# A change to a kernel

A Trainium2 kernel in raw Bass. Each change is traced through the code before it is run; then its result is given, and at the end why.

## The inputs

From the reference program:

~~~python
kernel_name = 'mk_decoder_postln_d2_seqx_r4_8726a9'
~~~

The reference program's inputs, by name, type and shape:

~~~text
x: float32 [4, 512, 256]
ctx_768: float32 [4, 64, 192]
mask_BxS2_bk0: bool [4, 64]
mask_BxS_bf1: bool [4, 512]
mask_BxS2_bf1: bool [4, 64]
L0_attn_W_qkv: float32 [256, 768]
L0_attn_b_qkv: float32 [768]
L0_attn_W_out: float32 [256, 256]
L0_attn_b_out: float32 [256]
L0_xattn_ln_x_g: float32 [192]
L0_xattn_ln_x_b: float32 [192]
L0_xattn_ln_l_g: float32 [256]
L0_xattn_ln_l_b: float32 [256]
L0_xattn_qn_g: float32 [64]
L0_xattn_kn_g: float32 [64]
L0_xattn_Wq: float32 [256, 256]
L0_xattn_Wkv: float32 [512, 192]
L0_xattn_Wlkv: float32 [512, 256]
L0_xattn_Wo: float32 [256, 256]
L0_xattn_bo: float32 [256]
L0_ffn_Wr: float32 [256, 8]
L0_ffn_W1: float32 [8, 256, 1024]
L0_ffn_W2: float32 [8, 1024, 256]
L1_attn_Wq: float32 [256, 1024]
L1_attn_Wk: float32 [256, 1024]
L1_attn_Wv: float32 [256, 1024]
L1_attn_pre_proj: float32 [16, 16]
L1_attn_post_proj: float32 [16, 16]
L1_attn_mem_k: float32 [16, 16, 64]
L1_attn_mem_v: float32 [16, 16, 64]
L1_attn_Wo: float32 [1024, 256]
L1_attn_bo: float32 [256]
L1_xattn_Wq: float32 [256, 128]
L1_xattn_Wk: float32 [192, 128]
L1_xattn_Wv: float32 [192, 256]
L1_xattn_W_film_in: float32 [256, 512]
L1_xattn_b_film_in: float32 [512]
L1_xattn_W_film_out: float32 [256, 512]
L1_xattn_b_film_out: float32 [512]
L1_xattn_g_norm_in: float32 [256]
L1_xattn_b_norm_in: float32 [256]
L1_xattn_g_norm_out: float32 [256]
L1_xattn_b_norm_out: float32 [256]
L1_xattn_g_ffn: float32 [256]
L1_xattn_b_ffn: float32 [256]
L1_xattn_W1: float32 [256, 1024]
L1_xattn_b1: float32 [1024]
L1_xattn_W2: float32 [1024, 256]
L1_xattn_b2: float32 [256]
L1_xattn_log_dt: float32 [256]
L1_xattn_A_re: float32 [256, 64]
L1_xattn_A_im: float32 [256, 64]
L1_xattn_C_re: float32 [256, 64]
L1_xattn_C_im: float32 [256, 64]
L1_xattn_D_skip: float32 [256]
L1_xattn_mod_gate: float32 []
L1_ffn_router_w: float32 [256, 64]
L1_ffn_router_b: float32 [64]
L1_ffn_w1: float32 [64, 256, 64]
L1_ffn_b1: float32 [64, 64]
L1_ffn_w2: float32 [64, 64, 256]
L1_ffn_b2: float32 [64, 256]
L1_ffn_sw1: float32 [2, 256, 512]
L1_ffn_sb1: float32 [2, 512]
L1_ffn_sw2: float32 [2, 512, 256]
L1_ffn_sb2: float32 [2, 256]
~~~

## The kernel

This version passes the check below. Parts that the changes do not touch are left out, as marked.

~~~python
from contextlib import ExitStack
import numpy as np
import concourse.bass as bass
from concourse import mybir
F32 = mybir.dt.float32
I32 = mybir.dt.int32
U8 = mybir.dt.uint8
ACT = mybir.ActivationFunctionType
ALU = mybir.AluOpType
AX = mybir.AxisListType
P = 128
B, S, D = 4, 512, 256
# ... lines 13 to 18 stand in the diff
        self.nc, self.dram = nc, dram
# ... lines 20 to 32 stand in the diff
    def ps(name, shape):
        return ctx.enter_context(nc.psum_tensor(f"{tag}_{name}", shape, F32))
    def sem(name):
        return ctx.enter_context(nc.semaphore(f"{tag}_{name}"))
    return sb, ps, sem
def turn_semaphores(nc, ctx, tag):
    taken = []
    def sem(name):
        taken.append(ctx.enter_context(nc.semaphore(f"{tag}_{name}")))
        return taken[-1]
# ... lines 43 to 47 left out
def recycle(nc):
    free = sorted(nc.released_uncleared_semaphores)
# ... lines 50 to 56 left out
def load_inputs(nc, G):
    with ExitStack() as ctx:
        sb, ps, sem = buffers(nc, ctx, "ld")
        loaded = sem("loaded")
        with nc.Block() as block:
            @block.sync
            def _(sp):
                sp.dma_start(G.ident[:], G.dram["c_ident"]).then_inc(loaded, 16)
                for b in range(B):
                    sp.dma_start(G.x[:, b * NT:(b + 1) * NT, :],
                                 G.dram["x"][b].rearrange("(t p) d -> p t d", p=P)).then_inc(loaded, 16)
                sp.wait_ge(loaded, 16 * (B + 1))
def chain(eng, sem):
    count = [0]
    def step(ins):
        count[0] += 1
        ins.then_inc(sem, 1)
        eng.wait_ge(sem, count[0])
    return step
def norm_stage(nc, G, tag, add=True, norm=True, turn=True, store=None, src=None, dst=None, gain=None):
    src = G.x if src is None else src
    dst = G.x if dst is None else dst
    with ExitStack() as ctx:
        sb, ps, sem = buffers(nc, ctx, tag)
        stats = sb("stats", [P, TT, 6])
        mv = G.mv
        std = sb("std", [P, TT])
        rstd = sb("rstd", [P, TT])
        gb = sb("gb", [P, 2, KD])
        pT = [ps(f"pT{i}", [P, NT, P]) for i in range(2)]
        moments_ready, std_ready, x_ready = sem("moments_ready"), sem("std_ready"), sem("x_ready")
        turned, copied, dve_steps, stored = sem("turned"), sem("copied"), sem("dve_steps"), sem("stored")
        loaded = sem("loaded")
# ... lines 90 to 93 left out
                def _(sp):
                    with nc.allow_non_contiguous_dma(reason="a gain's features onto partitions"):
                        for i, v in enumerate(gain):
                            sp.dma_start(gb[:, i, :], v.rearrange("(k p) -> p k", p=P)).then_inc(loaded, 16)
# ... lines 98 to 151 left out
                def _(sp):
                    for b in range(B):
                        sp.wait_ge(x_ready, sums + (b + 1) * NT)
                        sp.dma_start(store[b].rearrange("(t p) d -> p t d", p=P),
                                     dst[:, b * NT:(b + 1) * NT, :]).then_inc(stored, 16)
                    sp.wait_ge(stored, 16 * B)
# ... lines 158 to 161 left out
        sb, ps, sem = buffers(nc, ctx, "a0")
# ... lines 163 to 166 left out
        ones = sb("ones", [1, P])
# ... lines 168 to 178 left out
        py = [ps(f"py{i}", [P, D]) for i in range(2)]
        loaded = sem("loaded")
# ... lines 181 to 183 left out
        turned, cT_ready, y_full, y_done, dve_steps = sem("turned"), sem("cT_ready"), sem("y_full"), sem("y_done"), sem("dve_steps")
        one = sem("one")
# ... lines 186 to 188 left out
            def _(sp):
                sp.dma_start(w[:], d["L0_attn_W_qkv"].rearrange("(k p) n -> p k n", p=P)).then_inc(loaded, 16)
                sp.dma_start(bias[:], d["L0_attn_b_qkv"].rearrange("(a n) -> a n", a=1)).then_inc(loaded, 16)
                sp.dma_start(wo[:], d["L0_attn_W_out"].rearrange("(k p) n -> p k n", p=P)).then_inc(loaded, 16)
                sp.dma_start(bo[:], d["L0_attn_b_out"].rearrange("(a n) -> a n", a=1)).then_inc(loaded, 16)
# ... lines 194 to 206 left out
                def turn(i):
                    pe.wait_ge(cx_ready, i + 1)
                    if i >= 2:
                        pe.wait_ge(cT_ready, i - 1)
                    for k in range(KD):
                        ins = pe.transpose(pc[i % 2][:, k, :], cx[:, i % 2, k * P:(k + 1) * P], G.ident[:])
                    ins.then_inc(turned, 1)
# ... lines 214 to 333 left out
C, DC = 64, 192
PC = DC // 2
def context_stage(nc, G):
    with ExitStack() as ctx:
        sb, ps, sem = buffers(nc, ctx, "cx")
        raw = sb("raw", [C, B, DC])
        nrm = sb("nrm", [C, B, DC])
        stats = sb("stats", [C, B, 6])
        mv = sb("mv", [C, B, 2])
        std = sb("std", [C, B])
        gb = sb("gb", [PC, 2, 2])
        pT = [ps(f"pT{i}", [PC, 2, B, C]) for i in range(2)]
        loaded, moments, rooted, normed, turned, dve_steps = (
            sem("loaded"), sem("moments"), sem("rooted"), sem("normed"), sem("turned"), sem("dve_steps"))
# ... lines 348 to 350 left out
            def _(sp):
                sp.dma_start(raw[:], d["ctx_768"].rearrange("b c d -> c b d")).then_inc(loaded, 16)
                with nc.allow_non_contiguous_dma(reason="a gain's features onto partitions"):
                    sp.dma_start(gb[:, 0, :], d["L0_xattn_ln_x_g"].rearrange("(k p) -> p k", p=PC)).then_inc(loaded, 16)
                    sp.dma_start(gb[:, 1, :], d["L0_xattn_ln_x_b"].rearrange("(k p) -> p k", p=PC)).then_inc(loaded, 16)
# ... lines 356 to 373 left out
            def _(act):
                act.wait_ge(moments, 1)
                act.activation(std[:], std[:], ACT.Sqrt).then_inc(rooted, 1)
                act.wait_ge(turned, 1)
                act.copy(G.ctxT[:], pT[0][:].rearrange("p k b c -> p k (b c)"))
                act.wait_ge(turned, 2)
                for k in range(2):
                    act.activation(G.ctxnT[:, k, :], pT[1][:, k].rearrange("p b c -> p (b c)"), ACT.Identity,
                                   bias=gb[:, 1, k:k + 1], scale=gb[:, 0, k:k + 1])
            @block.tensor
            def _(pe):
                pe.wait_ge(loaded, 48)
                for i, src in enumerate((raw, nrm)):
                    if i == 1:
                        pe.wait_ge(normed, 1)
                    for k in range(2):
                        for b in range(B):
                            ins = pe.transpose(pT[i][:, k, b, :], src[:, b, k * PC:(k + 1) * PC], G.ident[0:C, 0:C])
                    ins.then_inc(turned, 1)
# ... lines 393 to 397 left out
        sbo, _, _ = buffers(nc, outer, "x0o")
# ... lines 399 to 406 left out
        sb, ps, sem = buffers(nc, ctx, "xp")
# ... lines 408 to 417 left out
        pT = [ps(f"pT{i}", [P, 4, P]) for i in range(3)]
        loaded, gained = sem("loaded"), sem("gained")
        qk_full, v_full, squared, summed = sem("qk_full"), sem("v_full"), sem("squared"), sem("summed")
        rooted, scaled, turned, stored, v_stored, dve_steps = (
            sem("rooted"), sem("scaled"), sem("turned"), sem("stored"), sem("v_stored"), sem("dve_steps"))
        d = G.dram
        N = TT + B
# ... lines 425 to 466 left out
                def turn(i):
                    n, h0 = part(i)
                    pe.wait_ge(scaled, i + 1)
                    if i >= 3:
                        pe.wait_ge(stored, i - 2)
                    for c in range(h0 // 2, 4):
                        ins = pe.transpose(pT[i % 3][:, c, 0:n],
                                           qk[0:n, i % 2, 2 * c:2 * c + 2, :].rearrange("p h c -> p (h c)"),
                                           G.ident[0:n, 0:n])
                    ins.then_inc(turned, 1)
# ... lines 477 to 494 left out
                def root(i):
                    n, h0 = part(i)
                    act.wait_ge(summed, i + 1)
                    if i >= 2:
                        act.wait_ge(scaled, i - 1)
                    act.activation(rms[0:n, i % 2, h0:], ss[0:n, i % 2, h0:], ACT.Sqrt, scale=1.0 / DX
                                   ).then_inc(rooted, 1)
# ... lines 502 to 552 left out
def cross_attend(nc, G, qT, kT, v, vc):
    with ExitStack() as ctx:
        sb, ps, sem = buffers(nc, ctx, "xa")
# ... lines 556 to 559 left out
        pick = sb("pick", [P, P])
# ... lines 561 to 567 left out
        pT = [ps(f"pT{i}", [P, NT, P]) for i in range(2)]
        misc = ps("misc", [P, 512])
        pC, py = misc[0:C, 0:2 * P].rearrange("p (a q) -> p a q", a=2), misc[:, D:2 * D]
        pO = ps("pO", [P, S])
        loaded, hidden, scored, maxed, exped = sem("loaded"), sem("hidden"), sem("scored"), sem("maxed"), sem("exped")
        normed, turned, pcopied, o_full, o_read = (
            sem("normed"), sem("turned"), sem("pcopied"), sem("o_full"), sem("o_read"))
        y_full, y_done, dve_steps = sem("y_full"), sem("y_done"), sem("dve_steps")
        d = G.dram
        PAIRS = B * HX2
        STEPS = PAIRS * NT
# ... lines 579 to 585 left out
        with nc.Block() as block:
            @block.sync
            def _(sp):
                sp.dma_start(wo[:], d["L0_xattn_WoT"].rearrange("(k p) n -> p k n", p=P)).then_inc(loaded, 16)
                sp.dma_start(bo[:], d["L0_xattn_bo"].partition_broadcast(P)).then_inc(loaded, 16)
                sp.dma_start(mask[:], d["mask_BxS2_bk0"].rearrange("b c -> (b c)").partition_broadcast(P)
                             ).then_inc(loaded, 16)
                sp.dma_start(pick[:], d["c_pick"]).then_inc(loaded, 16)
# ... lines 594 to 663 left out
            def _(act):
                def exps(s):
                    for a in range(2):
# ... lines 667 to 669 left out
                        act.activation(probs[:, s % 2, a, :], sc[a][:, 0:KEYS], ACT.Exp, bias=negmax[:, s % 2, a:a + 1],
                                       scale=1.0, accum_out=den[:, s % 2, a:a + 1]).then_inc(exped, 1)
                def copies(s):
                    p, t = s // NT, s % NT
                    if t == 0 and p >= 2:
                        act.wait_ge(o_full, p - 1)
                    cols = slice(t * P, (t + 1) * P)
                    for a in range(2):
                        act.wait_ge(turned, 3 * s + a + 1)
                        act.copy(pT_sb[:, p % 2, a, :, cols], pT[a][:]).then_inc(pcopied, 1)
                    act.wait_ge(turned, 3 * s + 3)
                    act.copy(pC_sb[:, p % 2, :, cols], pC).then_inc(pcopied, 1)
# ... lines 682 to 695 left out
            def _(dve):
# ... lines 697 to 700 left out
                dve.tensor_scalar(hide[:], hide[:], 1.0, 1e30, ALU.subtract, ALU.mult).then_inc(hidden, 1)
# ... lines 702 to 714 left out
                for s in range(-1, STEPS + 2 * NT):
                    if 0 <= s < STEPS:
                        normalise(s)
                    if out_of(s):
                        b, t = out_of(s)
                        dve.wait_ge(y_full, b * NT + t + 1)
                        dve.tensor_tensor(G.branch[:, b * NT + t, :], py, bo[:], ALU.add).then_inc(y_done, 1)
# ... lines 722 to 725 left out
        G.ctxnT = ctx.enter_context(nc.sbuf_tensor("ctxnT", [PC, 2, B * C], F32))
        context_stage(nc, G)
        l0_cross_body(nc, G)
def l0_cross_body(nc, G):
    norm_stage(nc, G, "nl", add=False, dst=G.branch,
               gain=(G.dram["L0_xattn_ln_l_g"], G.dram["L0_xattn_ln_l_b"]))
    l0_cross_attention(nc, G)
def cleared_attention(nc, G):
# ... lines 734 to 754 stand in the diff
TWO_PI = 6.283185
CHUNKS = 8
CW = D // CHUNKS
class ConvolutionKernel:
    def __init__(self, nc, G, ctx):
        sb, ps, sem = buffers(nc, ctx, "sk")
        self.nc, self.G = nc, G
# ... lines 762 to 767 left out
        self.whole = sb("whole", [P, CW, LO + 2 * HI])
        self.grow = sb("grow", [P, CW, LO + HI])
        self.V = sb("V", [P, D, LO])
        self.U = G.branch[:].rearrange("p t d -> p (t d)").rearrange("p (d n) -> p d n", n=HI)
        angle, whole, grow = (x[:].rearrange("p c n -> p (c n)") for x in (self.angle, self.whole, self.grow))
# ... lines 773 to 775 left out
        self.loaded, self.dve_steps = sem("loaded"), sem("dve_steps")
        self.exp_in, self.exp_out = sem("exp_in"), sem("exp_out")
        self.sin_in, self.sin_out = sem("sin_in"), sem("sin_out")
        self.steps = [0]
    def load(self, sp):
        d = self.G.dram
        for n, to in self.par.items():
# ... lines 783 to 790 left out
    def step(self, dve, ins):
        self.steps[0] += 1
        ins.then_inc(self.dve_steps, 1)
        dve.wait_ge(self.dve_steps, self.steps[0])
# ... lines 795 to 808 left out
        def step(ins):
            self.step(dve, ins)
# ... lines 811 to 856 left out
    def column(self, x, n, c):
        return x[:, c * CW:(c + 1) * CW].unsqueeze(2).to_broadcast([P, CW, n])
    def row(self, x, n):
# ... lines 860 to 865 stand in the diff
            dve.tensor_tensor(grow[:, :, 0:LO], self.column(self.ar, LO, c), self.row(self.low, LO), mult)
            dve.tensor_tensor(grow[:, :, LO:LO + HI], self.column(self.ar, HI, c), self.row(self.high, HI), mult
                              ).then_inc(self.exp_in, 1)
            dve.tensor_tensor(angle[:, :, self.LOW], self.column(self.tau, LO, c), self.row(self.low, LO), mult)
# ... lines 870 to 876 left out
        elif k == 2:
            self.step(dve, dve.tensor_scalar(whole[:], angle[:], MAGIC, MAGIC, ALU.add, ALU.subtract))
            dve.tensor_tensor(angle[:], angle[:], whole[:], ALU.subtract).then_inc(self.sin_in, 1)
# ... lines 880 to 893 left out
    def waves(self, act, c):
        act.wait_ge(self.sin_in, c + 2)
        act.activation(self.angle[:], self.angle[:], ACT.Sin, scale=TWO_PI).then_inc(self.sin_out, 1)
E0, F0 = 8, 1024
TOP0 = 2
class RoutedTokens:
    def __init__(self, sb, w1_loaded):
        self.gates = sb("gates", [P, TOP0, TT])
        self.slot = sb("slot", [P, TOP0, TT], I32)
        self.expert = sb("expert", [1, SLOTS], I32)
        self.w1 = sb("w1", [P, E0, KD, F0])
        self.w1_loaded = w1_loaded
def l0_route(nc, G, R, K):
# ... lines 907 to 912 stand in the diff
        place = sb("place", [1, SLOTS])
        lg = sb("lg", [P, TT, E0])
# ... lines 915 to 917 left out
        eq = sb("eq", [P, TT, E0, E0])
        chosen = sb("chosen", [P, TT, E0])
        PAD = TT // 2
        run = [sb(f"run{i}", [P, PAD + TT, E0]) for i in range(2)]
# ... lines 922 to 925 left out
        slot = sb("slot", [P, TOP0, TT])
# ... lines 927 to 931 left out
        loaded, full, shifted, exped, dve_steps = sem("loaded"), sem("full"), sem("shifted"), sem("exped"), sem("dve_steps")
        padded, counted, ranked = sem("padded"), sem("counted"), sem("ranked")
        d = G.dram
# ... lines 935 to 940 stand in the diff
                sp.dma_start(place[:], d["c_place"].rearrange("(a n) -> a n", a=1)).then_inc(loaded, 16)
                K.load(sp)
                for e_ in range(E0):
                    sp.dma_start(R.w1[:, e_], d["L0_ffn_W1"][e_].rearrange("(k p) f -> p k f", p=P)
                                 ).then_inc(R.w1_loaded, 16)
            @block.gpsimd
            def _(pool):
                pool.memset(ones[:], 1.0).then_inc(padded, 1)
                for x in run:
                    pool.memset(x[:, 0:PAD, :], 0.0).then_inc(padded, 1)
                for x in tiles:
# ... lines 952 to 958 stand in the diff
                                        start=(k == 0), stop=(k == KD - 1))
# ... lines 960 to 966 left out
                pe.matmul(out, ones[:], runs[:, (PAD - 1) * E0:(PAD + TT - 1) * E0], start=False, stop=True
                          ).then_inc(counted, 1)
            @block.scalar
# ... lines 970 to 981 stand in the diff
                                  ).then_inc(shifted, 1)
                dve.wait_ge(shifted, 1)
                this, other = lg[:].unsqueeze(3).to_broadcast(four), lg[:].unsqueeze(2).to_broadcast(four)
# ... lines 985 to 1024 left out
                step(dve.tensor_scalar(expert[:], expert[:], float(E0 - 1), None, ALU.min))
                dve.tensor_copy(R.expert[:], expert[:])
                for n in range(TOP0):
# ... lines 1028 to 1034 stand in the diff
    with ExitStack() as outer:
# ... lines 1036 to 1062 stand in the diff
        FT = F0 // P
        HF = FT // 2
        w2 = sb("w2", [P, 2, FT, D])
        xs = sb("xs", [P, 3, D])
        xsT = sb("xsT", [P, 2, KD, P])
        ys = sb("ys", [P, 3, D])
        flat = G.xT[:].rearrange("p k n -> p (k n)")
        h = [flat[:, i * F0:(i + 1) * F0] for i in range(2)]
        hT = [flat[:, (2 + i) * F0:(3 + i) * F0].rearrange("p (f q) -> p f q", f=FT) for i in range(2)]
        px = ps("px", [P, KD, P])
# ... lines 1073 to 1081 stand in the diff
            @block.sync
            def _(sp):
# ... lines 1084 to 1102 stand in the diff
                    if j + 3 < SLOTS:
# ... lines 1104 to 1112 stand in the diff
                def turn_rows(j):
                    pe.wait_ge(xs_loaded[j % 3], 16 * (j // 3 + 1))
                    if j >= 1:
                        pe.wait_ge(x_ready, j)
# ... lines 1117 to 1119 left out
                def hidden(j):
                    e = pe.value_load(R.expert[0:1, j:j + 1], min_val=0, max_val=E0 - 1)
                    pe.wait_ge(x_ready, j + 1)
# ... lines 1123 to 1138 left out
                def out(j):
                    pe.wait_ge(w2_loaded[j % 2], 16 * (j // 2 + 1))
                    if j >= 2:
                        pe.wait_ge(y_done, j - 1)
                    for f in range(FT):
                        if f % HF == 0:
                            pe.wait_ge(hT_ready, 2 * j + f // HF + 1)
# ... lines 1146 to 1151 stand in the diff
                for j in range(SLOTS):
                    turn_hidden(j)
# ... lines 1154 to 1159 stand in the diff
            def _(act):
                def rows(j):
                    act.wait_ge(x_turned, j + 1)
                    if j >= 2:
                        act.wait_ge(h_full, 2 * (j - 1))
                    act.copy(xsT[:, j % 2], px[:]).then_inc(x_ready, 1)
# ... lines 1166 to 1170 left out
                        act.activation(h[j % 2][:, half * 512:half * 512 + 512], ph[half][:], ACT.Relu).then_inc(h_done, 1)
                def result(j):
# ... lines 1173 to 1179 stand in the diff
                for j in range(SLOTS):
                    if j + 1 < SLOTS:
# ... lines 1182 to 1191 left out
            def _(dve):
                for j in range(SLOTS):
                    if j >= 2:
                        dve.wait_ge(y_full, j - 1)
# ... lines 1196 to 1201 stand in the diff
INNER1 = H1 * DH1
MEM = 16
# ... lines 1204 to 1267 left out
        sb, ps, sem = buffers(nc, ctx, "a1")
# ... lines 1269 to 1271 left out
        ones = sb("ones", [1, P])
        bo = sb("bo", [1, D])
        cut = sb("cut", [P, R8])
# ... lines 1275 to 1283 left out
        stage = sb("stage", [P, 2, 2 * KEYS1])
        rows = sb("rows", [P, 4, KEYS1])
# ... lines 1286 to 1299 left out
        loaded, mk_loaded, w_loaded, wk_loaded = sem("loaded"), sem("mk_loaded"), sem("w_loaded"), sem("wk_loaded")
# ... lines 1301 to 1307 left out
        dve_steps, found, compared, masked, inverted = (
            sem("dve_steps"), sem("found"), sem("compared"), sem("masked"), sem("inverted"))
        d = G.dram
        scale = DH1 ** -0.5
# ... lines 1312 to 1351 left out
                def keep(u):
                    _, n, j = u
                    b, i = l1_group(n)
                    wd = MEM + (i + 1) * P
                    x = first_unit[u]
                    sp.wait_ge(sc_read, fills_to(u))
                    sp.dma_start(G.l1_scores[b][i].rearrange("q (j a) w -> j q (a w)", a=2)[j],
                                 stage[:, x % 2, 0:2 * wd]).then_inc(stage_out[x % 2], 16)
# ... lines 1360 to 1771 left out
HV, DV = 4, 32
TOPV = 32
FR = 512
FT = FR // P
UNITS = TT // 2
def l1_modulated(nc, G):
    with ExitStack() as ctx:
        sb, ps, sem = buffers(nc, ctx, "lm")
# ... lines 1780 to 1784 left out
        keep = sb("keep", [P, TT])
        hide = sb("hide", [1, B, HV, C])
        ones = sb("ones", [1, P])
# ... lines 1788 to 1798 left out
        root = sb("root", [P, TT])
# ... lines 1800 to 1802 left out
        gate = sb("gate", [P, 1])
        skip = sb("skip", [P, D])
        dft = sb("dft", [P, NT, 2 * FR])
# ... lines 1806 to 1815 left out
        pf = [ps(f"pf{i}", [P, 512]) for i in range(2)]
# ... lines 1817 to 1819 left out
        hidden, spread_ready, rooted, again_ready = (
            sem("hidden"), sem("spread_ready"), sem("rooted"), sem("again_ready"))
        cleared, lone, bias_row = sem("cleared"), sem("lone"), sem("bias_row")
# ... lines 1823 to 1827 left out
        skipped, o_full, o_read, dve_steps = sem("skipped"), sem("o_full"), sem("o_read"), sem("dve_steps")
        d = G.dram
        scale = DV ** -0.5
# ... lines 1831 to 1840 left out
        with nc.Block() as block:
# ... lines 1842 to 2101 left out
            def _(dve):
# ... lines 2103 to 2107 left out
                def step(ins):
                    dve.wait_ge(dve_steps, mark(ins))
# ... lines 2110 to 2177 left out
                dve.tensor_scalar(again[:], again[:], EPS, None, ALU.add).then_inc(spread_ready, 1)
                dve.memset(ones[:], 1.0).then_inc(hidden, 1)
                dve.wait_ge(rooted, 1)
                dve.reciprocal(again[:], root[:]).then_inc(again_ready, 1)
# ... lines 2182 to 2209 left out
                for m in range(FT):
                    product(B - 1, m)
                for j in range(NT):
# ... lines 2213 to 2283 stand in the diff
def constants():
    query = np.arange(P)[:, None] // H1
    key = np.arange(R8)[None, :]
    turns = (np.arange(S)[:, None] * (2 * np.arange(FR)[None, :] + 1) % (4 * FR)) / (4 * FR)
    dft = np.concatenate([np.cos(2 * np.pi * turns), -np.sin(2 * np.pi * turns)], 1)
    real = (np.arange(P) < NS)[:, None]
    phase = np.where(real, 0.25, 0.0).astype(np.float32)
# ... lines 2291 to 2297 stand in the diff
            "c_inv": (dft.T / FR).astype(np.float32).copy(),
            "c_cut8": np.where(key > query, HIDE, 0).astype(np.float32)}
PAIRS, SHARED = E1 // 2, ES * FS // P
ITEMS = SHARED + PAIRS
FK = 4 * D // P
def l1_tail(nc, G, store):
    with ExitStack() as ctx:
        sb, ps, sem = buffers(nc, ctx, "tl")
# ... lines 2306 to 2311 left out
        stats = sb("stats", [P, TT, 6])
        mv = sb("mv", [P, TT, 2])
        std = sb("std", [P, TT])
        rstd = sb("rstd", [P, TT])
# ... lines 2316 to 2331 left out
        gate = sb("gate", [P, 4, S])
# ... lines 2333 to 2335 left out
        py = [ps(f"py{i}", [P, S]) for i in range(NT)]
        pT = [ps(f"pT{i}", [P, S]) for i in range(2)]
        mlp_in, expert_in, w2_in = sem("mlp_in"), sem("expert_in"), [sem(f"w2_in{i}") for i in range(2)]
        gain_in, small_in = sem("gain_in"), sem("small_in")
        moments, rooted, h_ready, x_ready = sem("moments"), sem("rooted"), sem("h_ready"), sem("x_ready")
        t_full, act_read, dve_read = sem("t_full"), sem("act_read"), sem("dve_read")
        h_full, h_done, y_full, y_read = sem("h_full"), sem("h_done"), sem("y_full"), sem("y_read")
        biased, shifted, exped, weighed = sem("biased"), sem("shifted"), sem("exped"), sem("weighed")
        cw_ready, kept, gate_in, ready, used = (
            sem("cw_ready"), sem("kept"), [sem(f"gate_in{i}") for i in range(4)], sem("ready"), sem("used"))
        ones, dve_steps, stored = sem("ones"), sem("dve_steps"), sem("stored")
# ... lines 2347 to 2365 left out
        with nc.Block() as block:
# ... lines 2367 to 2395 left out
                def keep(b):
                    sp.wait_ge(cw_ready, b + 1)
                    sp.dma_start(G.l1_gates[b], cw[0:E1, b * S:(b + 1) * S]).then_inc(kept, 16)
# ... lines 2399 to 2421 left out
            def _(pool):
                pool.memset(cw[E1:, :], 1.0).then_inc(ones, 1)
                pool.wait_ge(ones, 1)
                pool.wait_ge(small_in, 16 * 9)
                for b in range(B):
                    pool.wait_ge(h_ready, NT * (b + 1))
                    x = G.branch[:, tiles(b), :]
                    pool.tensor_tensor(x, x, bm2[:].unsqueeze(1).to_broadcast([P, NT, D]), ALU.add).then_inc(biased, 1)
# ... lines 2430 to 2553 left out
                def root(kind, b):
                    at = ROOTS.index((kind, b))
                    r = slice(NT, TT) if (kind, b) == ("nf", 1) else tiles(b)
                    act.wait_ge(moments, at + 1)
                    act.activation(std[:, r], rstd[:, r], ACT.Sqrt).then_inc(rooted, 1)
# ... lines 2559 to 2629 left out
            def _(dve):
# ... lines 2631 to 2701 left out
                def weighted(x):
# ... lines 2703 to 2707 left out
                    dve.tensor_tensor(hT[:, r % 3, :], act_out[:, x % 3, :], gate[:, r % 4, :], ALU.mult).then_inc(ready, 1)
# ... lines 2709 to 2742 left out
                normal_x("out", B - 1)
def build(nc, dram, out):
# ... lines 2745 to 2752 stand in the diff
        load_inputs(nc, G)
        norm_stage(nc, G, "n0", add=False, norm=False)
# ... lines 2755 to 2761 stand in the diff
def kernel(**inputs):
    import concourse.bacc as bacc
    from concourse.bass_utils import run_bass_kernel_spmd
    nc = bacc.Bacc("TRN2", target_bir_lowering=False, num_devices=1)
    arrays, dram = {}, {}
# ... lines 2767 to 2776 left out
    for name, a in (given | constants()).items():
        a = a.reshape(1) if a.ndim == 0 else a
        arrays[f"in_{name}"] = a
        dram[name] = nc.dram_tensor(f"in_{name}", a.shape, U8 if a.dtype == np.bool_ else mybir.dt.from_np(a.dtype), kind="ExternalInput").ap()
# ... lines 2781 to 2784 left out
~~~

## The check

Each version is built for the chip and then run in the instruction-level simulator with its race detector on. The run must end, and the outputs must be finite and agree with the reference within bounds. A version can fail by a data race, a semaphore race, a deadlock, NaN or inf, wrong values, a read of memory that it has not written, or a refusal by the build. The simulator fills memory that was never written with NaN and refuses most reads of bytes that still belong to an earlier tile.

## Change 1, to the kernel above

~~~diff
--- before.py
+++ after.py
@@ -13,6 +13,7 @@
 NT = S // P
 TT = B * NT
 KD = D // P
+ROW = D + 2
 EPS = 1e-5
 class Shared:
     def __init__(self, nc, ctx, dram):
@@ -20,13 +21,15 @@
         def sb(name, shape):
             return ctx.enter_context(nc.sbuf_tensor(name, shape, F32))
         self.x = sb("x", [P, TT, D])
-        self.branch = sb("branch", [P, TT, D])
+        room = sb("branch", [P, TT * ROW])
+        self.branch = room[:, 0:TT * D].rearrange("p (t d) -> p t d", t=TT)
+        self.packed = room[:].rearrange("p (t w) -> p t w", t=TT)
         self.xT = sb("xT", [P, KD, B * S])
         self.ident = sb("ident", [P, P])
         self.mv = sb("mv", [P, TT, 2])
         self.ctxT = ctx.enter_context(nc.sbuf_tensor("ctxT", [PC, 2, B * C], F32))
-        self.scattered = ctx.enter_context(nc.semaphore("scattered"))
-        self.fetched = [ctx.enter_context(nc.semaphore(f"fetched{b}")) for b in range(B)]
+        self.scattered = [ctx.enter_context(nc.semaphore(f"scattered{i}")) for i in range(B + 1)]
+        self.returned = [ctx.enter_context(nc.semaphore(f"returned{i}")) for i in range(3)]
 def buffers(nc, ctx, tag):
     def sb(name, shape, dt=F32):
         return ctx.enter_context(nc.sbuf_tensor(f"{tag}_{name}", shape, dt))
@@ -734,21 +737,26 @@
     with ExitStack() as ctx:
         sb, ps, sem = buffers(nc, ctx, "z0")
         blank = sb("blank", [P, D])
-        blanked, cleared = sem("blanked"), sem("cleared")
+        none = sb("none", [P, SLOTS, 2])
+        blanked, filled, cleared = sem("blanked"), sem("filled"), sem("cleared")
         with nc.Block() as block:
             @block.gpsimd
             def _(pool):
                 pool.memset(blank[:], 0.0).then_inc(blanked, 1)
             @block.sync
             def _(sp):
+                by_place = G.sorted_x.rearrange("(j p) w -> p j w", p=P)
+                sp.dma_start(none[:], G.dram["c_none"]).then_inc(filled, 16)
                 sp.wait_ge(blanked, 1)
-                sp.dma_start(G.sorted_x.rearrange("(j p) d -> p j d", p=P),
-                             blank[:].unsqueeze(1).to_broadcast([P, SLOTS, D])).then_inc(cleared, 16)
+                sp.dma_start(by_place[:, :, 0:D], blank[:].unsqueeze(1).to_broadcast([P, SLOTS, D])).then_inc(cleared, 16)
+                sp.wait_ge(filled, 16)
+                with nc.allow_non_contiguous_dma(reason="place and gate of a row without a token"):
+                    sp.dma_start(by_place[:, :, D:ROW], none[:]).then_inc(cleared, 16)
         l0_attention(nc, G)
         with nc.Block() as block:
             @block.sync
             def _(sp):
-                sp.wait_ge(cleared, 16)
+                sp.wait_ge(cleared, 32)
 NS = 64
 LO, HI = 32, 16
 MAGIC = 1.5 * 2 ** 23
@@ -860,6 +868,7 @@
         return x[:].unsqueeze(1).to_broadcast([P, CW, n])
     LOW, COS, SIN = slice(0, LO), slice(LO, LO + HI), slice(LO + HI, LO + 2 * HI)
     PIECES = 4
+    STEPS = 7
     def piece(self, dve, c, k):
         angle, whole, grow, mult = self.angle, self.whole, self.grow, ALU.mult
         if k == 0:
@@ -907,6 +916,7 @@
     with ExitStack() as ctx:
         sb, ps, sem = buffers(nc, ctx, "r0")
         wr = sb("wr", [P, KD, E0])
+        rows = sb("rows", [P, TT])
         below = sb("below", [P, E0, E0])
         before = sb("before", [P, P])
         ones = sb("ones", [P, P])
@@ -935,6 +945,7 @@
         with nc.Block() as block:
             @block.sync
             def _(sp):
+                sp.dma_start(rows[:], d["c_rows"]).then_inc(loaded, 16)
                 sp.dma_start(wr[:], d["L0_ffn_Wr"].rearrange("(k p) n -> p k n", p=P)).then_inc(loaded, 16)
                 sp.dma_start(below[:], d["c_below"].partition_broadcast(P)).then_inc(loaded, 16)
                 sp.dma_start(before[:], d["c_before"]).then_inc(loaded, 16)
@@ -952,7 +963,7 @@
                     pool.memset(x[:, 0:E0 // 2], 0.0).then_inc(padded, 1)
             @block.tensor
             def _(pe):
-                pe.wait_ge(loaded, 64)
+                pe.wait_ge(loaded, 80)
                 for t in range(TT):
                     for k in range(KD):
                         ins = pe.matmul(pl[:, t, :], G.xT[:, k, t * P:(t + 1) * P], wr[:, k, :],
@@ -970,12 +981,14 @@
             def _(act):
                 act.wait_ge(shifted, 1)
                 act.activation(e[:], lg[:], ACT.Exp).then_inc(exped, 1)
+                for t in range(TT):
+                    act.copy(G.packed[:, t, 0:D], G.x[:, t, :])
             @block.vector
             def _(dve):
                 step = chain(dve, dve_steps)
                 four = [P, TT, E0, E0]
                 all_ = [P, TT, E0]
-                dve.wait_ge(loaded, 64)
+                dve.wait_ge(loaded, 80)
                 dve.wait_ge(full, 1)
                 step(dve.reduce_max(top[:], pl[:], AX.X))
                 dve.tensor_tensor(lg[:], pl[:], top[:].unsqueeze(2).to_broadcast(all_), ALU.subtract
@@ -1028,7 +1041,10 @@
                     ins = dve.tensor_tensor(eq[:, :, n, :], eq[:, :, n, :], e[:], ALU.mult)
                 step(ins)
                 for n in range(TOP0):
-                    dve.reduce_sum(R.gates[:, n, :], eq[:, :, n, :], AX.X)
+                    ins = dve.reduce_sum(R.gates[:, n, :], eq[:, :, n, :], AX.X)
+                step(ins)
+                dve.tensor_copy(G.packed[:, :, D], rows[:])
+                dve.tensor_copy(G.packed[:, :, D + 1], R.gates[:, 0, :])
 SLOTS = TOP0 * TT + E0 - 1
 FAR = 65536.0
 def l0_ffn(nc, G):
@@ -1036,27 +1052,36 @@
         sb = buffers(nc, outer, "f0o")[0]
         R = RoutedTokens(sb, outer.enter_context(nc.semaphore("f0o_w1_loaded")))
         K = ConvolutionKernel(nc, G, outer)
+        K.taps = sb("taps", [P, NT, D])
         l0_route(nc, G, R, K)
         l0_sort(nc, G, R, K)
         l0_experts(nc, G, R, K)
-        l0_combine(nc, G, R, K)
+        l0_combine_and_norm(nc, G, R, K)
 def l0_sort(nc, G, R, K):
     with ExitStack() as ctx:
         sb, ps, sem = buffers(nc, ctx, "s0")
+        second = sem("second")
         with nc.Block() as block:
             @block.gpsimd
             def _(pool):
-                for t in range(TT):
-                    for n in range(TOP0):
+                for n in range(TOP0):
+                    for t in range(TT):
+                        if n:
+                            pool.wait_ge(second, t // NT + 1)
                         pool.indirect_dma_start(G.sorted_x, bass.IndirectOffsetOnAxis(ap=R.slot[:, n, t:t + 1], axis=0),
-                                                G.x[:, t, :], None).then_inc(G.scattered, 16)
-                pool.wait_ge(G.scattered, 16 * TOP0 * TT)
+                                                G.packed[:, t, :], None).then_inc(G.scattered[t // NT if n == 0 else B], 16)
+                pool.wait_ge(G.scattered[B], 16 * TT)
             @block.scalar
             def _(act):
                 K.coefficients_act(act)
             @block.vector
             def _(dve):
                 K.coefficients_dve(dve)
+                for b in range(B):
+                    r = slice(b * NT, (b + 1) * NT)
+                    dve.wait_ge(G.scattered[b], 16 * NT)
+                    dve.tensor_scalar(G.packed[:, r, D], G.packed[:, r, D], float(TT * P), None, ALU.add)
+                    dve.tensor_copy(G.packed[:, r, D + 1], R.gates[:, 1, r]).then_inc(second, 1)
 def l0_experts(nc, G, R, K):
     with ExitStack() as ctx:
         sb, ps, sem = buffers(nc, ctx, "f0")
@@ -1073,9 +1098,15 @@
         ph = [ps(f"ph{i}", [P, 512]) for i in range(2)]
         pT = [ps(f"pT{i}", [P, HF, P]) for i in range(2)]
         py = [ps(f"py{i}", [P, D]) for i in range(2)]
+        pk = ps("pk", [LO, CW, HI])
+        tapped, taps_read = sem("tapped"), sem("taps_read")
+        made = K.steps[0]
         xs_loaded = [sem(f"xs_loaded{i}") for i in range(3)]
         w2_loaded = [sem(f"w2_loaded{i}") for i in range(2)]
-        y_stored = [sem(f"y_stored{i}") for i in range(3)]
+        meta = sb("meta", [P, SLOTS, 2])
+        place = sb("place", [P, SLOTS], I32)
+        meta_in, placed = sem("meta_in"), sem("placed")
+        y_stored = G.returned
         x_turned, x_ready, h_full, h_done = sem("x_turned"), sem("x_ready"), sem("h_full"), sem("h_done")
         h_turned, hT_ready, y_full, y_done = sem("h_turned"), sem("hT_ready"), sem("y_full"), sem("y_done")
         with nc.Block() as block:
@@ -1084,19 +1115,18 @@
                 def rows(j):
                     if j >= 3:
                         sp.wait_ge(x_turned, j - 2)
-                    sp.dma_start(xs[:, j % 3, :], G.sorted_x[j * P:(j + 1) * P, :]).then_inc(xs_loaded[j % 3], 16)
+                    sp.dma_start(xs[:, j % 3, :], G.sorted_x[j * P:(j + 1) * P, 0:D]).then_inc(xs_loaded[j % 3], 16)
                 def second(j):
                     if j >= 2:
                         sp.wait_ge(y_full, j - 1)
                     e = sp.value_load(R.expert[0:1, j:j + 1], min_val=0, max_val=E0 - 1)
                     sp.dma_start(w2[:, j % 2], G.dram["L0_ffn_W2"][bass.ds(e, 1)].rearrange("a (k p) f -> p (a k) f", p=P)
                                  ).then_inc(w2_loaded[j % 2], 16)
-                def store(j):
-                    sp.wait_ge(y_done, j + 1)
-                    sp.dma_start(G.sorted_y[j * P:(j + 1) * P, :], ys[:, j % 3, :]).then_inc(y_stored[j % 3], 16)
                 rows(0)
                 rows(1)
                 second(0)
+                with nc.allow_non_contiguous_dma(reason="place and gate of each sorted row"):
+                    sp.dma_start(meta[:], G.sorted_x.rearrange("(j p) w -> p j w", p=P)[:, :, D:ROW]).then_inc(meta_in, 16)
                 rows(2)
                 second(1)
                 for j in range(SLOTS):
@@ -1104,9 +1134,15 @@
                         rows(j + 3)
                     if j + 2 < SLOTS:
                         second(j + 2)
-                    store(j)
+            @block.gpsimd
+            def _(pool):
+                pool.wait_ge(placed, 1)
+                for j in range(SLOTS):
+                    pool.wait_ge(y_done, j + 1)
+                    pool.indirect_dma_start(G.token_y, bass.IndirectOffsetOnAxis(ap=place[:, j:j + 1], axis=0),
+                                            ys[:, j % 3, :], None).then_inc(y_stored[j % 3], 16)
                 for i in range(3):
-                    sp.wait_ge(y_stored[i], 16 * len(range(i, SLOTS, 3)))
+                    pool.wait_ge(y_stored[i], 16 * len(range(i, SLOTS, 3)))
             @block.tensor
             def _(pe):
                 pe.wait_ge(R.w1_loaded, 16 * E0)
@@ -1146,6 +1182,13 @@
                         ins = pe.matmul(py[j % 2][:], hT[j % 2][:, f, :], w2[:, j % 2, f, :],
                                         start=(f == 0), stop=(f == FT - 1))
                     ins.then_inc(y_full, 1)
+                def taps(c):
+                    pe.wait_ge(K.dve_steps, made + K.STEPS * (c + 1))
+                    if c >= 1:
+                        pe.wait_ge(taps_read, c)
+                    for i in range(CW):
+                        ins = pe.matmul(pk[:, i, :], K.V[:, CW * c + i, :], K.U[:, CW * c + i, :], start=True, stop=True)
+                    ins.then_inc(tapped, 1)
                 turn_rows(0)
                 turn_rows(1)
                 hidden(0)
@@ -1154,6 +1197,8 @@
                     if j + 1 < SLOTS:
                         hidden(j + 1)
                     out(j)
+                    if j % K.PIECES == 1 and 1 <= j // K.PIECES <= CHUNKS:
+                        taps(j // K.PIECES - 1)
                     if j + 2 < SLOTS:
                         turn_rows(j + 2)
             @block.scalar
@@ -1173,7 +1218,9 @@
                     act.wait_ge(y_full, j + 1)
                     if j >= 3:
                         act.wait_ge(y_stored[j % 3], 16 * (j // 3))
-                    act.copy(ys[:, j % 3, :], py[j % 2][:]).then_inc(y_done, 1)
+                    if j == 0:
+                        act.wait_ge(meta_in, 16)
+                    act.activation(ys[:, j % 3, :], py[j % 2][:], ACT.Identity, scale=meta[:, j, 1:2]).then_inc(y_done, 1)
                 rows(0)
                 rows(1)
                 relu(0)
@@ -1196,6 +1243,16 @@
                     for half in range(2):
                         dve.wait_ge(h_turned, 2 * j + half + 1)
                         dve.tensor_copy(hT[j % 2][:, half * HF:half * HF + HF, :], pT[half][:]).then_inc(hT_ready, 1)
+                    if j == 0:
+                        dve.wait_ge(meta_in, 16)
+                        dve.tensor_copy(place[:], meta[:, :, 0]).then_inc(placed, 1)
+                    c = j // K.PIECES - 1
+                    if j % K.PIECES == 2 and 0 <= c < CHUNKS:
+                        dve.wait_ge(tapped, c + 1)
+                        for a in range(4):
+                            ins = dve.tensor_copy(K.taps[32 * a:32 * a + 32, :, CW * c:CW * c + CW],
+                                                  pk[:, :, :].rearrange("l c (j a) -> l a j c", a=4)[:, a])
+                        ins.then_inc(taps_read, 1)
                     if j // K.PIECES < CHUNKS:
                         K.piece(dve, j // K.PIECES, j % K.PIECES)
 H1, DH1 = 16, 64
@@ -2213,71 +2270,109 @@
                     result(B - 1, j)
 E1, F1, TOPE = 64, 64, 8
 ES, FS = 2, 512
-def l0_combine(nc, G, R, K):
+def l0_combine_and_norm(nc, G, R, K):
     with ExitStack() as ctx:
-        sb, ps, sem = buffers(nc, ctx, "sp")
-        kl = sb("kl", [P, NT, D])
-        pk = [ps(f"pk{i}", [LO, 32, HI]) for i in range(2)]
+        sb, ps, sem = buffers(nc, ctx, "cn")
+        stats = sb("stats", [P, TT, 6])
+        mv = sb("mv", [P, TT, 2])
+        std = sb("std", [P, TT])
+        rstd = sb("rstd", [P, TT])
         pf = [ps(f"pf{i}", [P, 512]) for i in range(2)]
-        summed, copied, stored, weighed = sem("summed"), sem("copied"), sem("stored"), sem("weighed")
-        dft_in, spectrum, kept = sem("dft_in"), sem("spectrum"), sem("kept")
-        N = D // 32
+        pT = [ps(f"pT{i}", [P, NT, P]) for i in range(2)]
+        dft_in, spectrum, kept, stored = sem("dft_in"), sem("spectrum"), sem("kept"), sem("stored")
+        moments, rooted, x_ready = sem("moments"), sem("rooted"), sem("x_ready")
+        turned, copied, dve_steps = sem("turned"), sem("copied"), sem("dve_steps")
+        fetched = [[sem(f"fetched{b}_{n}") for n in range(TOP0)] for b in range(B)]
         room = R.w1[:].rearrange("p e k f -> p (e k f)")
         Y, T = TOP0 * TT * D, NT * 2 * FR
         y = room[:, 0:Y].rearrange("p (n t d) -> p n t d", n=TOP0, t=TT)
         dft = room[:, Y:Y + T].rearrange("p (k f) -> p k f", k=NT)
         kf = room[:, Y + T:Y + T + 2 * FT * D].rearrange("p (n d) -> p n d", d=D)
         with nc.Block() as block:
-            @block.gpsimd
-            def _(pool):
-                for t in range(TT):
-                    for n in range(TOP0):
-                        pool.indirect_dma_start(y[:, n, t, :], None, G.sorted_y,
-                                                bass.IndirectOffsetOnAxis(ap=R.slot[:, n, t:t + 1], axis=0)
-                                                ).then_inc(G.fetched[t // NT], 16)
             @block.tensor
             def _(pe):
-                for n in range(N):
-                    if n >= 2:
-                        pe.wait_ge(copied, n - 1)
-                    for i in range(32):
-                        ins = pe.matmul(pk[n % 2][:, i, :], K.V[:, 32 * n + i, :], K.U[:, 32 * n + i, :],
-                                        start=True, stop=True)
-                    ins.then_inc(summed, 1)
-                pe.wait_ge(dft_in, 16)
-                pe.wait_ge(copied, N)
-                for m in range(2 * FT):
+                def transform(m):
                     if m >= 2:
                         pe.wait_ge(kept, m - 1)
                     for k in range(NT):
-                        ins = pe.matmul(pf[m % 2][:, 0:D], dft[:, k, m * P:(m + 1) * P], kl[:, k, :],
+                        ins = pe.matmul(pf[m % 2][:, 0:D], dft[:, k, m * P:(m + 1) * P], K.taps[:, k, :],
                                         start=(k == 0), stop=(k == NT - 1))
                     ins.then_inc(spectrum, 1)
+                def turn(b):
+                    pe.wait_ge(x_ready, NT * (b + 1))
+                    for k in range(KD):
+                        n = b * KD + k
+                        if n >= 2:
+                            pe.wait_ge(copied, n - 1)
+                        for q in range(NT):
+                            ins = pe.transpose(pT[n % 2][:, q, :], G.x[:, b * NT + q, k * P:(k + 1) * P], G.ident[:])
+                        ins.then_inc(turned, 1)
+                pe.wait_ge(dft_in, 16)
+                for m in range(FT):
+                    transform(m)
+                turn(0)
+                for m in range(FT, 2 * FT):
+                    transform(m)
+                for b in range(1, B):
+                    turn(b)
             @block.scalar
             def _(act):
-                for m in range(2 * FT):
+                def keep(m):
                     act.wait_ge(spectrum, m + 1)
                     act.copy(kf[:, m, :], pf[m % 2][:, 0:D]).then_inc(kept, 1)
+                def root(b):
+                    r = slice(b * NT, (b + 1) * NT)
+                    act.wait_ge(moments, b + 1)
+                    act.activation(std[:, r], rstd[:, r], ACT.Sqrt).then_inc(rooted, 1)
+                def copies(b):
+                    for k in range(KD):
+                        n = b * KD + k
+                        act.wait_ge(turned, n + 1)
+                        act.copy(G.xT[:, k, b * S:(b + 1) * S], pT[n % 2][:].rearrange("p a b -> p (a b)")
+                                 ).then_inc(copied, 1)
+                for m in range(FT):
+                    keep(m)
+                root(0)
+                copies(0)
+                for m in range(FT, 2 * FT):
+                    keep(m)
+                for b in range(1, B):
+                    root(b)
+                    copies(b)
             @block.vector
             def _(dve):
-                for n in range(N):
-                    dve.wait_ge(summed, n + 1)
-                    for a in range(4):
-                        ins = dve.tensor_copy(kl[32 * a:32 * a + 32, :, 32 * n:32 * n + 32],
-                                              pk[n % 2][:, :, :].rearrange("l c (j a) -> l a j c", a=4)[:, a])
-                    ins.then_inc(copied, 1)
-                for t in range(TT):
-                    if t % NT == 0:
-                        dve.wait_ge(G.fetched[t // NT], 16 * TOP0 * NT)
-                    dve.tensor_scalar(G.branch[:, t, :], y[:, 0, t, :], R.gates[:, 0, t:t + 1], None, ALU.mult
-                                      ).then_inc(weighed, 1)
-                for t in range(TT):
-                    dve.wait_ge(weighed, t + 1)
-                    dve.scalar_tensor_tensor(G.branch[:, t, :], y[:, 1, t, :], R.gates[:, 1, t:t + 1],
-                                             G.branch[:, t, :], ALU.mult, ALU.add)
+                step = chain(dve, dve_steps)
+                for b in range(B):
+                    r = range(b * NT, (b + 1) * NT)
+                    rr = slice(b * NT, (b + 1) * NT)
+                    for n in range(TOP0):
+                        dve.wait_ge(fetched[b][n], 16)
+                        step(dve.tensor_tensor(G.x[:, rr, :], G.x[:, rr, :], y[:, n, rr, :], ALU.add))
+                    for t in r:
+                        ins = dve.bn_stats(stats[:, t, :], G.x[:, t, :])
+                    step(ins)
+                    for t in r:
+                        ins = dve.bn_aggr(mv[:, t, :], stats[:, t, :])
+                    step(ins)
+                    dve.tensor_scalar(rstd[:, rr], mv[:, rr, 1], EPS, None, ALU.add).then_inc(moments, 1)
+                    dve.wait_ge(rooted, b + 1)
+                    step(dve.reciprocal(rstd[:, rr], std[:, rr]))
+                    for t in r:
+                        dve.tensor_scalar(G.x[:, t, :], G.x[:, t, :], mv[:, t, 0:1], rstd[:, t:t + 1],
+                                          ALU.subtract, ALU.mult).then_inc(x_ready, 1)
             @block.sync
             def _(sp):
+                def rows(b, n):
+                    t = (n * B + b) * NT
+                    sp.dma_start(y[:, n, b * NT:(b + 1) * NT, :],
+                                 G.token_y[t * P:(t + NT) * P, :].rearrange("(t p) d -> p t d", p=P)
+                                 ).then_inc(fetched[b][n], 16)
+                for n in range(TOP0):
+                    rows(0, n)
                 sp.dma_start(dft, G.dram["c_dft"].rearrange("(k p) f -> p k f", p=P)).then_inc(dft_in, 16)
+                for b in range(1, B):
+                    for n in range(TOP0):
+                        rows(b, n)
                 sp.wait_ge(kept, 2 * FT)
                 sp.dma_start(G.s4d_spectrum, kf.rearrange("p n d -> p (n d)")).then_inc(stored, 16)
                 sp.wait_ge(stored, 16)
@@ -2291,7 +2386,10 @@
     half = np.where(real, [[2.0, 0.0, 0.0, -2.0]], [[0.0, -2.0, -2.0, 0.0]]).astype(np.float32)
     pick = np.zeros((P, P), np.float32)
     pick[[0, P // 2]] = 1.0
-    return {"c_pick": pick, "c_before": np.triu(np.ones((P, P), np.float32), 1), "c_place": np.arange(SLOTS, dtype=np.float32),
+    rows = np.arange(TT)[None, :] * P + np.arange(P)[:, None]
+    none = np.zeros((P, SLOTS, 2), np.float32)
+    none[:, :, 0] = (TOP0 * TT + np.arange(SLOTS)[None, :]) * P + np.arange(P)[:, None]
+    return {"c_rows": rows.astype(np.float32), "c_none": none, "c_pick": pick, "c_before": np.triu(np.ones((P, P), np.float32), 1), "c_place": np.arange(SLOTS, dtype=np.float32),
             "c_ident": np.eye(P, dtype=np.float32), "c_below": np.tril(np.ones((E0, E0), np.float32), -1),
             "c_phase": phase, "c_half": half, "c_low": np.arange(LO, dtype=np.float32),
             "c_high": LO * np.arange(HI, dtype=np.float32), "c_dft": dft.astype(np.float32),
@@ -2745,8 +2843,8 @@
     with ExitStack() as ctx:
         G = Shared(nc, ctx, dram)
         G.s4d_spectrum = nc.dram_tensor("s4d_spectrum", (P, 2 * FT * D), F32).ap()
-        G.sorted_x = nc.dram_tensor("sorted_x", (SLOTS * P, D), F32).ap()
-        G.sorted_y = nc.dram_tensor("sorted_y", (SLOTS * P, D), F32).ap()
+        G.sorted_x = nc.dram_tensor("sorted_x", (SLOTS * P, ROW), F32).ap()
+        G.token_y = nc.dram_tensor("token_y", ((TOP0 * TT + SLOTS) * P, D), F32).ap()
         G.l1_gates = nc.dram_tensor("l1_gates", (B, E1, S), F32).ap()
         G.l1_scores = [[nc.dram_tensor(f"l1_scores{b}{i}", (P, H1, MEM + (i + 1) * P), F32).ap() for i in range(NT)]
                        for b in range(B)]
@@ -2755,7 +2853,8 @@
         for i, stage in enumerate((cleared_attention, l0_cross, l0_ffn, l1_attention)):
             stage(nc, G)
             recycle(nc)
-            norm_stage(nc, G, f"n{i + 1}", add=stage is not l1_attention)
+            if stage is not l0_ffn:
+                norm_stage(nc, G, f"n{i + 1}", add=stage is not l1_attention)
         l1_modulated(nc, G)
         recycle(nc)
         l1_tail(nc, G, out)
~~~

### Trace

1. Hunks in order.
- `Shared`: `room` is [P, 16·258]; `branch` views its first 4096 columns and `packed` views all of it. Semaphores: `scattered` ×5, `returned` ×3.
- `cleared_attention`: `none` [P,39,2], `filled`, and a second DMA on `cleared` (wait 32).
- `STEPS = 7`.
- `l0_route`: `rows`, `loaded` 80, ACT copies x into `packed`, DVE fills columns D and D+1.
- `l0_ffn`: `K.taps`. `l0_sort`: scatters in two passes, `second`.
- `l0_experts`: `pk`, `tapped`, `taps_read`, `meta`, `place`; the store moves to gpsimd as a scatter into `token_y`; ACT scales by the gate; PE runs the taps.
- `l0_combine_and_norm` replaces combine and norm n3; constants and DRAM shapes follow.

2. Views. `TT * ROW` = 4128 floats and `branch` takes 0..4095. `K.U` needs D·HI = 256·16 = 4096, so it fits and still merges to a flat row. `U` and `packed` share bytes: the scatters read `packed` in `l0_sort`, while `piece` runs in `l0_experts`. `pool.wait_ge(G.scattered[B], 16 * TT)` plus DVE's waits on `scattered[b]` finish every scatter before that block ends. Whether `coefficients_dve` uses `U` as scratch is in lines left out.

3. Clearing. Two DMAs add 16 each to `cleared`, and the wait for 32 needs both in full. Their columns, 0:D and D:ROW, are disjoint. `none` is read after `sp.wait_ge(filled, 16)`, and `blank` after `blanked`. Both buffers live until the `ExitStack` ends, after the wait. Every row of `sorted_x` is therefore written in all 258 columns.

4. Route. The loads on `loaded` are rows, wr, below, before and place: 5·16 = 80, which both waits match. ACT writes `packed[:, t, 0:D]` and DVE writes columns D and D+1: no shared bytes. Does the copy of `R.gates[:, 0, :]` read an unfinished reduction? `step(ins)` waits on the second reduction, issued after the first on the strict FIFO Vector queue, so gate 0 is finished too.

5. Sort. For n=0, t=0..3 add 64 to `scattered[0]`; DVE waits `16 * NT` = 64, the full sum of those four. Only then does it add 2048 to column D and replace column D+1. `second` sits on the latter instruction, behind the add in the same FIFO. Pool's n=1 pass waits for 1 at t=0..3, 2 at t=4..7, and 4 at t=12..15. Pool issues all n=0 scatters before its first `second` wait, so no cycle forms. The Trainium skill warns that different in-flight DMAs can fill one another's count on a shared semaphore; every wait here is for the total issued.

6. Indices. Token t·128+p is 0..2047 for n=0 and 2048..4095 for n=1. Row j·128+p without a token carries (32+j)·128+p, 4096..9087. `token_y` has (32+39)·128 = 9088 rows. Indices are unique and exact in fp32, so a scatter has no duplicate. Reader base: n=1, b=2 gives t = (4+2)·4 = 24, row 3072 = 2048+8·128, which agrees.

7. Expert stores. `meta` loads [P,39,2]; ACT waits `meta_in` at j=0 before its scale read, and DVE waits it before the int32 copy to `place`. Pool waits `placed`, then `y_done` j+1. ACT rewrites ys slot 0 at j=3 after `y_stored[0]` reaches 16, which only j=0's scatter can supply; at j=38 it waits `y_stored[2]` ≥ 192, the twelve scatters 2,5,..,35. The final waits are 13·16 on each. `Identity` with a [P,1] scale is a legal ACTIVATE. Removing `store(j)` from sync removes a `y_done` wait there, but `rows` keeps `x_turned` and `second` keeps `y_full`, which protect their own buffers.

8. PSUM. `pk` is 32·16·4 = 2048 bytes, one bank. Banks: px 1, ph 2, pT 2, py 2, pk 1, eight in all even at one bank each. Each taps matmul starts and stops alone, so clearing the bank's bits loses no partial sum.

9. Taps order. Chunk 0's pieces run on DVE at j=0..3, PE's `taps(0)` follows `out(5)`, and DVE's copy is at j=6. DVE at j=6 first needs `turn_hidden(6)`, which PE issues after `taps(0)`; `taps(0)` needs only DVE's j=3. Chunk 7: pieces j=28..31, taps at j=33, copy at j=34, below 39. `taps(1)` at PE j=9 waits `taps_read` 1 from DVE j=6. No cycle appears.

10. Does `made + K.STEPS * (c + 1)` cover the last V and U writes of the chunk? `made` is read after `l0_sort` has been traced, so the base is right. The wait holds only if a chunk makes seven steps and the last V/U write belongs to the seventh or precedes it. Step k=2 shows one; the other pieces are left out. Previously a block boundary stood between `piece` and PE, so this wait replaces it. It stays open: no printed line contradicts 7, and none proves it.

11. Tap copy. `pk` viewed as [32, 4, 4, 32] and indexed at a gives [32,4,32]; the destination `K.taps[32a:32a+32, :, 32c:32c+32]` has that shape. Eight chunks fill all 256 columns before the next block reads them.

12. SBUF. `K.taps` adds 4096 bytes to the experts phase, `meta` 312, `place` 156, `branch` 128: about 4.6 KiB. Visible large buffers there, w1 64 KiB, V 32, shared about 51, whole and grow 14, w2 16, xs/xsT/ys 8, come to 185 KiB before `angle` and the parameters, against about 208 usable. The total cannot be formed because lines 762 to 767 are left out.

13. Combine. Room in w1: 8192 + 4096 + 2048 = 14336 of 16384 floats. Each `fetched[b][n]` has one DMA, wait 16. The DVE chain steps between x+y0, x+y1, bn_stats and bn_aggr; `moments` guards rstd for ACT, `rooted` returns it, and the reciprocal is stepped before use as a scalar. `x_ready` reaches 4(b+1), the value `turn(b)` waits for.

14. PE and ACT orders match: m=0..3, b=0, m=4..7, b=1..3. `transform(4)` waits `kept` 3, given before `root(0)`. `turn(1)` starts at n=2 and waits `copied` 1. DVE waits only on DMA and ACT's `rooted`, which follows its `moments`, so the chain ends. pf and pT take four banks, guarded by `kept` and `copied`.

15. Skipping norm n3 leaves x normalised and `xT` filled by the new block. `G.mv` is not rewritten there; printed lines show no consumer of that value from this stage.

16. Forecast: pass. The riskiest new access is PE's read of `K.V` and `K.U`, closed by the wait `made + K.STEPS * (c + 1)` if seven is right; if a chunk makes more steps than seven, a data race could come first. A lack of SBUF space is the next possibility. No printed line shows a fault.

Verdict before the run: it passes the check (chance of passing: 73 in 100).

### Result

The version passed the check.

## Why change 1 passed

A near version failed with a data race:

~~~text
RaceCondition: Single-core race (core 0)
WRITE(token_y) without proper synchronization with prior op WRITE(token_y) that updates returned2 to 192, but this WRITE only waited on returned2 >= 176. Both are SDMA packets (numbered per (queue, engine) ring, over the whole run, in the order their producers registered them): prior is packet #67 on SWDGE queue 0 (qPoolDynamic) engine 6; current is packet #68 on SWDGE queue 0 (qPoolDynamic) engine 6: same ring (engine 6), but no packet from #67 up to (not including) #68 carries DMB or WB, and a bit on the later packet itself orders nothing before it. Remedy: DMB or WB on the earlier packet (o [cut]
[cut]
~~~

From that version to this one (the hunks that bear on the fault; 4 others are left out):

~~~diff
--- before.py
+++ after.py
@@ -737,6 +737,7 @@
     with ExitStack() as ctx:
         sb, ps, sem = buffers(nc, ctx, "z0")
-        blank = sb("blank", [P, ROW])
-        blanked, cleared = sem("blanked"), sem("cleared")
+        blank = sb("blank", [P, D])
+        none = sb("none", [P, SLOTS, 2])
+        blanked, filled, cleared = sem("blanked"), sem("filled"), sem("cleared")
         with nc.Block() as block:
             @block.gpsimd
@@ -745,15 +746,16 @@
             @block.sync
             def _(sp):
+                by_place = G.sorted_x.rearrange("(j p) w -> p j w", p=P)
+                sp.dma_start(none[:], G.dram["c_none"]).then_inc(filled, 16)
                 sp.wait_ge(blanked, 1)
-                with nc.allow_non_contiguous_dma(reason="one number for each partition"):
-                    sp.dma_start(blank[:, D:D + 1], G.dram["c_rows"][:, TT:TT + 1]).then_inc(blanked, 16)
-                sp.wait_ge(blanked, 17)
-                sp.dma_start(G.sorted_x.rearrange("(j p) d -> p j d", p=P),
-                             blank[:].unsqueeze(1).to_broadcast([P, SLOTS, ROW])).then_inc(cleared, 16)
+                sp.dma_start(by_place[:, :, 0:D], blank[:].unsqueeze(1).to_broadcast([P, SLOTS, D])).then_inc(cleared, 16)
+                sp.wait_ge(filled, 16)
+                with nc.allow_non_contiguous_dma(reason="place and gate of a row without a token"):
+                    sp.dma_start(by_place[:, :, D:ROW], none[:]).then_inc(cleared, 16)
         l0_attention(nc, G)
         with nc.Block() as block:
             @block.sync
             def _(sp):
-                sp.wait_ge(cleared, 16)
+                sp.wait_ge(cleared, 32)
 NS = 64
 LO, HI = 32, 16
@@ -2385,6 +2387,8 @@
     pick = np.zeros((P, P), np.float32)
     pick[[0, P // 2]] = 1.0
-    rows = (np.arange(TT + 1)[None, :] + (np.arange(TT + 1) == TT) * (TOP0 - 1) * TT) * P + np.arange(P)[:, None]
-    return {"c_rows": rows.astype(np.float32), "c_pick": pick, "c_before": np.triu(np.ones((P, P), np.float32), 1), "c_place": np.arange(SLOTS, dtype=np.float32),
+    rows = np.arange(TT)[None, :] * P + np.arange(P)[:, None]
+    none = np.zeros((P, SLOTS, 2), np.float32)
+    none[:, :, 0] = (TOP0 * TT + np.arange(SLOTS)[None, :]) * P + np.arange(P)[:, None]
+    return {"c_rows": rows.astype(np.float32), "c_none": none, "c_pick": pick, "c_before": np.triu(np.ones((P, P), np.float32), 1), "c_place": np.arange(SLOTS, dtype=np.float32),
             "c_ident": np.eye(P, dtype=np.float32), "c_below": np.tril(np.ones((E0, E0), np.float32), -1),
             "c_phase": phase, "c_half": half, "c_low": np.arange(LO, dtype=np.float32),
@@ -2841,5 +2845,5 @@
         G.s4d_spectrum = nc.dram_tensor("s4d_spectrum", (P, 2 * FT * D), F32).ap()
         G.sorted_x = nc.dram_tensor("sorted_x", (SLOTS * P, ROW), F32).ap()
-        G.token_y = nc.dram_tensor("token_y", ((TOP0 * TT + 1) * P, D), F32).ap()
+        G.token_y = nc.dram_tensor("token_y", ((TOP0 * TT + SLOTS) * P, D), F32).ap()
         G.l1_gates = nc.dram_tensor("l1_gates", (B, E1, S), F32).ap()
         G.l1_scores = [[nc.dram_tensor(f"l1_scores{b}{i}", (P, H1, MEM + (i + 1) * P), F32).ap() for i in range(NT)]
~~~

The easiest place to break was the scatter of expert results, `pool.indirect_dma_start(G.token_y, ...)`. Pool waits only for `y_done`, so scatters of different slots are in flight together. `ys` has three slots, and ACT's wait on `y_stored[j % 3]` orders slot j's scatter after slot j-3's, but nothing orders it after the two scatters just before it. Those are safe only if they never name the same row of `token_y`.

The constant `none[:, :, 0] = (TOP0 * TT + np.arange(SLOTS)[None, :]) * P + np.arange(P)[:, None]` secures that. A sorted row without a token gets row (32+j)·128+p, unique to its slot and partition, and `token_y` has (32+39)·128 = 9088 rows. Token rows are unique too: 0 to 2047 for the first choice and 2048 to 4095 for the second.

The near version gave every empty row of a partition one place, (16+16)·128+p, through `blank[:, D:D + 1]`, and `token_y` had only (32+1)·128 rows. Two slots with empty rows then wrote the same bytes. The message names exactly that: two writes of `token_y`, the later having waited only for `returned2` >= 176 while the earlier brings it to 192. The rule, in the message and on the DMA skill page, is that sharing a queue and an engine does not by itself order the writes of two DMAs; the page's means of ordering them is a wait on the earlier one's semaphore.

The trace in hindsight. Step 6 decided it: "Indices are unique", with empty rows at (32+j)·128+p, 4096 to 9087, in 9088 rows. It stated this for each scatter; the same uniqueness across scatters is what the near version lacked. Step 7 counts hold: 12 scatters give 192, and 13 each at the end.

Step 10 rested on left-out pieces for seven steps per chunk, step 12 on left-out buffers, and steps 2 and 15 on unseen lines. The pass settles the simulator's ordering of V and U, the space and the unseen uses as the checker sees them; the chip was not run.

To carry over. When stores become indirect scatters that overlap in flight, check that destination rows are unique across all the scatters, padding rows included, since neither a shared queue nor a shared engine orders two DMA writes.
